# Moving the turn of the gated activations from TensorE and PSUM to VectorE 32×32 block transposes with a DRAM round trip, and rescheduling the tower loads around it

A Trainium2 kernel in raw Bass, reviewed for correctness before it was run.

## The reference

~~~python
import numpy as np
import jax
import jax.numpy as jnp
def _softmax(x, axis=-1):
    return jax.nn.softmax(x, axis=axis)
def _gelu(x):
    return jax.nn.gelu(x, approximate=True)
def _silu(x):
    return jax.nn.silu(x)
def _sigmoid(x):
    return jax.nn.sigmoid(x)
def _layernorm(x, axis=-1, eps=1e-05):
    m = jnp.mean(x, axis=axis, keepdims=True)
    v = jnp.var(x, axis=axis, keepdims=True)
    return (x - m) / jnp.sqrt(v + eps)
def _scatter_add(tgt, idx, src, axis=0):
    return tgt.at[idx].add(src)
def _segment_sum(src, seg, n):
    return jax.ops.segment_sum(src, seg, n)
kernel_name = 'mk_rec_standalone_d1_rec_r8_e4d2de'
def setup_inputs(seed: int=0):
    np.random.seed(seed)
    _w = jnp.asarray
    def _rec_inputs():
        import jax
        import jax.numpy as jnp
        _rk = jax.random.key(seed)
        r_x = -0.000292821 + 1.00034 * jax.random.normal(jax.random.fold_in(_rk, 1), (2048, 1024), jnp.float32)
        return r_x
    r_x = _rec_inputs()
    def _L0_rec_setup():
        import jax, jax.numpy as jnp
        import numpy as np
        B, D, H, E, T, HT = (512, 1024, 1024, 8, 4, 512)
        key = jax.random.key(seed)
        ks = jax.random.split(key, 5)
        s = lambda fan_in: 1.0 / np.sqrt(fan_in)
        x = jax.random.normal(ks[0], (B, D), dtype=jnp.float32)
        We = jax.random.uniform(ks[1], (E, H, D), dtype=jnp.float32, minval=-s(D), maxval=s(D))
        Wg = jax.random.uniform(ks[2], (T, E, D), dtype=jnp.float32, minval=-s(D), maxval=s(D))
        Wt1 = jax.random.uniform(ks[3], (T, HT, H), dtype=jnp.float32, minval=-s(H), maxval=s(H))
        Wt2 = jax.random.uniform(ks[4], (T, HT), dtype=jnp.float32, minval=-s(HT), maxval=s(HT))
        return {'x': x, 'We': We, 'Wg': Wg, 'Wt1': Wt1, 'Wt2': Wt2}
    _L0_rec_all = _L0_rec_setup()
    _L0_rec_in = {k: v for k, v in _L0_rec_all.items() if k in ('We', 'Wg', 'Wt1', 'Wt2')}
    del _L0_rec_all
    return {'r_x': r_x, 'L0_rec_We': _L0_rec_in['We'], 'L0_rec_Wg': _L0_rec_in['Wg'], 'L0_rec_Wt1': _L0_rec_in['Wt1'], 'L0_rec_Wt2': _L0_rec_in['Wt2']}
def reference(r_x, L0_rec_We, L0_rec_Wg, L0_rec_Wt1, L0_rec_Wt2):
    import jax
    import jax.numpy as jnp
    def _L0_rec_ref(x, We, Wg, Wt1, Wt2):
        import jax, jax.numpy as jnp
        import numpy as np
        B, D, H, E, T, HT = (512, 1024, 1024, 8, 4, 512)
        expert_out = jax.nn.relu(jnp.einsum('bd,ehd->bhe', x, We))
        gate = jax.nn.softmax(jnp.einsum('bd,ted->bet', x, Wg), axis=1)
        gated = jnp.einsum('bhe,bet->bht', expert_out, gate)
        h1 = jax.nn.relu(jnp.einsum('bht,tkh->bkt', gated, Wt1))
        out = jnp.einsum('bkt,tk->bt', h1, Wt2)
        return out
    y = _L0_rec_ref(r_x, L0_rec_We, L0_rec_Wg, L0_rec_Wt1, L0_rec_Wt2)
    return y
_drawn_inputs = setup_inputs
def setup_inputs(seed=0):
    import zlib
    import numpy as np
    out = dict(_drawn_inputs(seed))
    spreads = {}
    factors = {}
    for name, (base, spread) in spreads.items():
        noise = np.random.default_rng([zlib.crc32(name.encode()), seed]).standard_normal(out[name].shape)
        drawn = base * np.exp(spread * noise) if base else spread * noise
        out[name] = jnp.asarray(drawn.astype(out[name].dtype))
    for name, factor in factors.items():
        out[name] = (out[name] * factor).astype(out[name].dtype)
    return out
~~~

## The kernel before

This version passed the check below.

~~~python
from contextlib import ExitStack
import concourse.bass as bass
from concourse import mybir
F32 = mybir.dt.float32
F32R = mybir.dt.float32r
ALU = mybir.AluOpType
ACT = mybir.ActivationFunctionType
AX_X = mybir.AxisListType.X
P = 128
N = 512
PIECES = 4
def mmoe_kernel(nc, x, we, wg, wt1, wt2, out):
    CHUNKS, _, KT, ROWS = x.shape
    HALVES = 2
    EXPERTS = we.shape[0] // HALVES
    TASKS = wt1.shape[0]
    TILES = ROWS // P
    EXPERT_STEPS = EXPERTS * HALVES
    STEPS = EXPERT_STEPS + TASKS
    UNITS = STEPS * TILES
    TURNS = TASKS * TILES
    GATES = TASKS * EXPERTS
    KP = KT // PIECES
    KH = KT // 2
    we_rows = we.rearrange("s p k n -> (s p) (k n)")
    wt1_rows = wt1.rearrange("s p k n -> (s p) (k n)")
    x_rows = x.rearrange("c p k n -> (c p) (k n)")
    with ExitStack() as ctx:
        def sb(name, shape, dt=F32):
            return ctx.enter_context(nc.sbuf_tensor(name, shape, dt))
        def sem(name):
            return ctx.enter_context(nc.semaphore(name))
        raw = [sb(f"raw{h}", [P, KH, N]) for h in range(2)]
        x_high = sb("x_high", [P, KT, ROWS], F32R)
        x_low = sb("x_low", [P, KT, ROWS], F32R)
        slab_high = [sb(f"slab_high{b}", [P, KT, N], F32R) for b in range(2)]
        slab_low = [sb(f"slab_low{b}", [P, KT, N], F32R) for b in range(2)]
        gated = sb("gated", [P, TILES, TASKS, HALVES * N])
        x0_raw = gated[:, 0, :, :].rearrange("p t (a n) -> p (t a) n", n=ROWS)
        gt_high = [sb(f"gt_high{b}", [P, KT, P], F32R) for b in range(2)]
        gt_low = [sb(f"gt_low{b}", [P, KT, P], F32R) for b in range(2)]
        wg_raw = sb("wg_raw", [P, KT, GATES])
        wg_split = sb("wg_split", [P, KT, P], F32R)
        wt2_all = sb("wt2_all", [P, TASKS, N])
        ident = sb("ident", [P, P])
        fold = sb("fold", [2 * GATES, GATES])
        top = sb("top", [P, TURNS])
        shifted = sb("shifted", [P, TURNS, EXPERTS])
        expd = sb("expd", [P, TURNS, EXPERTS])
        total = sb("total", [P, TURNS])
        inv = sb("inv", [P, TURNS])
        gate = sb("gate", [P, TURNS, EXPERTS])
        result = sb("result", [P, TURNS])
        results = sb("results", [P, CHUNKS * TURNS])
        z = [ctx.enter_context(nc.psum_tensor(f"z{i}", [P, N], F32)) for i in range(TILES)]
        turn = [ctx.enter_context(nc.psum_tensor(f"turn{b}", [P, KT, P], F32)) for b in range(2)]
        parts_ps = turn[0][:, 0:ROWS // P, :].rearrange("p a b -> p (a b)")
        logits_ps = turn[1][:, 0, :].rearrange("p (g e) -> p g e", e=EXPERTS)
        parts = gated[0:2 * GATES, TILES - 1, 0, 0:ROWS].rearrange("g (i r) -> g i r", r=P)
        raw_in = [sem(f"raw_in{h}") for h in range(2)]
        x0_in = [sem(f"x0_in{q}") for q in range(PIECES)]
        wg_in = sem("wg_in")
        wt2_in = sem("wt2_in")
        ident_zero = sem("ident_zero")
        ident_made = sem("ident_made")
        wg_zero = sem("wg_zero")
        wg_high_made = sem("wg_high_made")
        wg_low_made = sem("wg_low_made")
        fold_made = sem("fold_made")
        high_made = sem("high_made")
        low_made = sem("low_made")
        x_high_made = sem("x_high_made")
        x_low_made = sem("x_low_made")
        chunk_begun = sem("chunk_begun")
        parts_done = sem("parts_done")
        parts_copied = sem("parts_copied")
        logits_done = sem("logits_done")
        shifted_made = sem("shifted_made")
        expd_made = sem("expd_made")
        chain = sem("chain")
        unit_done = sem("unit_done")
        relu_made = sem("relu_made")
        unit_read = sem("unit_read")
        turned = sem("turned")
        gt_high_made = sem("gt_high_made")
        gt_low_made = sem("gt_low_made")
        gathered = sem("gathered")
        stored = sem("stored")
        block = ctx.enter_context(nc.Block())
        @block.sync
        def _(sp):
            def load_half(src, row, h):
                return sp.dma_start(raw[h][:, :, :].rearrange("p k n -> p (k n)"),
                                    src[bass.ds(row, P), h * KH * N:(h + 1) * KH * N]).then_inc(raw_in[h], 16)
            def load(src, row, slabs_before):
                for h in range(2):
                    sp.wait_ge(low_made, (slabs_before - 1) * PIECES + 2 * (h + 1))
                    load_half(src, row, h)
            def slabs(c):
                with sp.Fori(1, EXPERT_STEPS) as j:
                    load(we_rows, j * P, c * STEPS + j)
                with sp.Fori(0, TASKS) as t:
                    load(wt1_rows, t * P, c * STEPS + EXPERT_STEPS + t)
            x0_flat = x0_raw.rearrange("p k n -> p (k n)")
            def load_x0(q):
                piece = slice(q * KP * ROWS, (q + 1) * KP * ROWS)
                sp.dma_start(x0_flat[:, piece], x_rows[0:P, piece]).then_inc(x0_in[q], 16)
            load_x0(0)
            load_half(we_rows, 0, 0)
            sp.dma_start(wg_raw[:, :, :], wg).then_inc(wg_in, 16)
            for q in range(1, PIECES):
                load_x0(q)
            load_half(we_rows, 0, 1)
            sp.dma_start(wt2_all[:, :, :], wt2.partition_broadcast(P)).then_inc(wt2_in, 16)
            with sp.Fori(0, CHUNKS - 1) as c:
                slabs(c)
                load(x_rows, (c + 1) * P, (c + 1) * STEPS)
                for h in range(2):
                    sp.wait_ge(x_low_made, (c + 1) * PIECES + 2 * (h + 1))
                    load_half(we_rows, 0, h)
            slabs(CHUNKS - 1)
            sp.wait_ge(gathered, CHUNKS)
            sp.dma_start(out, results[:, :]).then_inc(stored, 16)
            sp.wait_ge(stored, 16)
        def low_of(eng, low, high, value, q):
            return eng.tensor_tensor(low[:, q * KP:(q + 1) * KP, :], value,
                                     high[:, q * KP:(q + 1) * KP, :].bitcast(F32), ALU.subtract)
        def raw_piece(q):
            at = q * KP % KH
            return raw[q * KP // KH][:, at:at + KP, :]
        @block.gpsimd
        def _(pool):
            nc.gpsimd.memset(wg_split[:, :, 2 * GATES:].bitcast(F32), 0.0).then_inc(wg_zero, 1)
            nc.gpsimd.memset(ident[:, :], 0.0).then_inc(ident_zero, 1)
            pool.wait_ge(ident_zero, 1)
            nc.gpsimd.affine_select(out=ident[:, :], in_=ident[:, :], compare_op=ALU.not_equal, fill=1.0,
                                    base=0, pattern=[[-1, P]], channel_multiplier=1).then_inc(ident_made, 1)
            def slab_lows(s, b):
                for q in range(PIECES):
                    pool.wait_ge(high_made, s * PIECES + q + 1)
                    low_of(nc.gpsimd, slab_low[b], slab_high[b], raw_piece(q), q).then_inc(low_made, 1)
            def chunk_lows(c):
                with pool.Fori(0, STEPS // 2) as i:
                    for b in range(2):
                        slab_lows(c * STEPS + i * 2 + b, b)
            with pool.Fori(0, CHUNKS - 1) as c:
                chunk_lows(c)
                for q in range(PIECES):
                    pool.wait_ge(x_high_made, (c + 1) * PIECES + q + 1)
                    low_of(nc.gpsimd, x_low, x_high, raw_piece(q), q).then_inc(x_low_made, 1)
            chunk_lows(CHUNKS - 1)
        @block.scalar
        def _(act):
            def high_of(high, value, q):
                return nc.scalar.activation(high[:, q * KP:(q + 1) * KP, :], value, ACT.Copy)
            def half_loaded(h, n):
                act.wait_ge(raw_in[h], n * 16)
            def slab_highs(c, j, b, halves=(0, 1)):
                for h in halves:
                    half_loaded(h, c * (STEPS + 1) + j + 1)
                    for q in range(h * 2, h * 2 + 2):
                        high_of(slab_high[b], raw_piece(q), q).then_inc(high_made, 1)
            def next_x_highs(c, h):
                half_loaded(h, (c + 1) * (STEPS + 1))
                for q in range(h * 2, h * 2 + 2):
                    high_of(x_high, raw_piece(q), q).then_inc(x_high_made, 1)
            def relu(c, j, i):
                act.wait_ge(unit_done, c * UNITS + j * TILES + i + 1)
                nc.scalar.activation(z[i][:, :], z[i][:, :], ACT.Relu).then_inc(relu_made, 1)
            def round_turned(c, t, i):
                act.wait_ge(unit_done, c * UNITS + (EXPERT_STEPS + t) * TILES + i - 1)
                act.wait_ge(turned, c * TURNS + t * TILES + i + 1)
                nc.scalar.activation(gt_high[i % 2][:, :, :], turn[i % 2][:, :, :],
                                     ACT.Copy).then_inc(gt_high_made, 1)
            def experts(c):
                act.wait_ge(chunk_begun, c + 1)
                slab_highs(c, 1, 1)
                act.wait_ge(shifted_made, c + 1)
                nc.scalar.activation(expd[:, :, :], shifted[:, :, :], ACT.Exp).then_inc(expd_made, 1)
                for i in range(TILES):
                    relu(c, 0, i)
                with act.Fori(0, EXPERTS - 1) as e:
                    for half in range(HALVES):
                        j = e * HALVES + half + 1
                        act.wait_ge(unit_done, c * UNITS + j * TILES)
                        slab_highs(c, j + 1, half)
                        for i in range(TILES):
                            relu(c, j, i)
                j = EXPERT_STEPS - 1
                act.wait_ge(unit_done, c * UNITS + j * TILES)
                slab_highs(c, j + 1, 0)
                for i in range(TILES):
                    if i == TILES - 1:
                        round_turned(c, 0, 0)
                    relu(c, j, i)
            def towers(c, last):
                for t in range(TASKS):
                    j = EXPERT_STEPS + t
                    if t < TASKS - 1:
                        act.wait_ge(unit_done, c * UNITS + j * TILES)
                        slab_highs(c, j + 1, (j + 1) % 2)
                    for i in range(TILES):
                        if (t, i) < (TASKS - 1, TILES - 1):
                            round_turned(c, t + (i + 1) // TILES, (i + 1) % TILES)
                        if not last and t == TASKS - 2 and i >= TILES - 2:
                            next_x_highs(c, i - (TILES - 2))
                        if not last and t == TASKS - 1 and i < 2:
                            slab_highs(c + 1, 0, 0, halves=(i,))
            def x0_highs(q):
                act.wait_ge(x0_in[q], 16)
                high_of(x_high, x0_raw[:, q * KP:(q + 1) * KP, :], q).then_inc(x_high_made, 1)
            x0_highs(0)
            slab_highs(0, 0, 0, halves=(0,))
            act.wait_ge(wg_in, 16)
            nc.scalar.activation(wg_split[:, :, 0:GATES], wg_raw[:, :, :], ACT.Copy).then_inc(wg_high_made, 1)
            for q in range(1, PIECES):
                x0_highs(q)
            slab_highs(0, 0, 0, halves=(1,))
            with act.Fori(0, CHUNKS - 1) as c:
                experts(c)
                towers(c, last=False)
            experts(CHUNKS - 1)
            towers(CHUNKS - 1, last=True)
        @block.tensor
        def _(pe):
            def product(i, k, left_high, left_low, b):
                right_high, right_low = slab_high[b][:, k, :], slab_low[b][:, k, :]
                first = nc.tensor.matmul(z[i][:, :], left_high, right_high, start=(k == 0), stop=False)
                nc.tensor.matmul(z[i][:, :], left_high, right_low, start=False, stop=False)
                last = nc.tensor.matmul(z[i][:, :], left_low, right_high, start=False, stop=(k == KT - 1))
                return first, last
            def expert_product(i, k, b):
                rows = slice(i * P, (i + 1) * P)
                return product(i, k, x_high[:, k, rows], x_low[:, k, rows], b)
            def expert_unit(i, b):
                for k in range(KT):
                    _, last = expert_product(i, k, b)
                last.then_inc(unit_done, 1)
            def tower_unit(i, b):
                for k in range(KT):
                    _, last = product(i, k, gt_high[i % 2][:, k, :], gt_low[i % 2][:, k, :], b)
                last.then_inc(unit_done, 1)
            def slab_split(c, j, q=PIECES - 1):
                pe.wait_ge(low_made, (c * STEPS + j) * PIECES + q + 1)
            def x_split(c, q):
                pe.wait_ge(x_low_made, c * PIECES + q + 1)
            def bank_free(c, j, i):
                pe.wait_ge(unit_read, c * UNITS + j * TILES + i + 1)
            def gate_parts(c):
                x_split(c, PIECES - 1)
                for k in range(KT):
                    nc.tensor.matmul(parts_ps, wg_split[:, k, :], x_high[:, k, :], start=(k == 0), stop=False)
                    last = nc.tensor.matmul(parts_ps, wg_split[:, k, :], x_low[:, k, :],
                                            start=False, stop=(k == KT - 1))
                last.then_inc(parts_done, 1)
            def gate_logits(c):
                pe.wait_ge(parts_copied, c + 1)
                for i in range(TILES):
                    last = nc.tensor.matmul(turn[1][:, 0, i * GATES:(i + 1) * GATES], parts[:, i, :], fold[:, :],
                                            start=True, stop=True)
                last.then_inc(logits_done, 1)
            def first_step(c):
                for q in range(PIECES):
                    x_split(c, q)
                    slab_split(c, 0, q)
                    for i in range(TILES):
                        if q == 0:
                            bank_free(c, 0, i)
                        for k in range(q * KP, (q + 1) * KP):
                            first, last = expert_product(i, k, 0)
                            if (i, k) == (0, 0):
                                first.then_inc(chunk_begun, 1)
                        if q == PIECES - 1:
                            last.then_inc(unit_done, 1)
                    if q == 0:
                        gate_parts(c)
                    if q == 1:
                        gate_logits(c)
            def transposes(c, t, i):
                if t == 0:
                    pe.wait_ge(unit_read, c * UNITS + EXPERT_STEPS * TILES + i + 1)
                if (t, i) > (0, 1):
                    pe.wait_ge(gt_low_made, c * TURNS + t * TILES + i - 1)
                for k in range(KT):
                    last = nc.tensor.transpose(turn[i % 2][:, k, :], gated[:, i, t, k * P:(k + 1) * P],
                                               ident[:, :])
                last.then_inc(turned, 1)
            pe.wait_ge(ident_made, 1)
            pe.wait_ge(wg_zero, 1)
            pe.wait_ge(wg_low_made, 1)
            pe.wait_ge(fold_made, 1)
            with pe.Fori(0, CHUNKS) as c:
                first_step(c)
                with pe.Fori(0, EXPERTS - 1) as e:
                    for half in range(HALVES):
                        j = e * HALVES + half + 1
                        slab_split(c, j)
                        for i in range(TILES):
                            bank_free(c, j, i)
                            expert_unit(i, (half + 1) % 2)
                j = EXPERT_STEPS - 1
                slab_split(c, j)
                for i in range(TILES):
                    if i == TILES - 1:
                        transposes(c, 0, 0)
                    bank_free(c, j, i)
                    expert_unit(i, j % 2)
                for t in range(TASKS):
                    slab_split(c, EXPERT_STEPS + t)
                    for i in range(TILES):
                        if (t, i) < (TASKS - 1, TILES - 1):
                            transposes(c, t + (i + 1) // TILES, (i + 1) % TILES)
                        pe.wait_ge(gt_low_made, c * TURNS + t * TILES + i + 1)
                        bank_free(c, EXPERT_STEPS + t, i)
                        tower_unit(i, t % 2)
        @block.vector
        def _(dve):
            LINKS = 4
            def wide(v):
                return v[:, :].rearrange("p (g o) -> p g o", o=1).to_broadcast([P, TURNS, EXPERTS])
            def softmax(c):
                dve.wait_ge(parts_done, c + 1)
                nc.vector.tensor_copy(parts, parts_ps[0:2 * GATES, :].rearrange("g (i r) -> g i r", r=P)
                                      ).then_inc(parts_copied, 1)
                dve.wait_ge(logits_done, c + 1)
                nc.vector.tensor_reduce(top[:, :], logits_ps, AX_X, ALU.max).then_inc(chain, 1)
                dve.wait_ge(chain, c * LINKS + 1)
                nc.vector.tensor_tensor(shifted[:, :, :], logits_ps, wide(top),
                                        ALU.subtract).then_inc(shifted_made, 1)
                dve.wait_ge(expd_made, c + 1)
                nc.vector.tensor_reduce(total[:, :], expd[:, :, :], AX_X, ALU.add).then_inc(chain, 1)
                dve.wait_ge(chain, c * LINKS + 2)
                nc.vector.reciprocal(inv[:, :], total[:, :]).then_inc(chain, 1)
                dve.wait_ge(chain, c * LINKS + 3)
                nc.vector.tensor_tensor(gate[:, :, :], expd[:, :, :], wide(inv), ALU.mult).then_inc(chain, 1)
                dve.wait_ge(chain, c * LINKS + 4)
            def add_expert(c, j, e, half, i, first=False):
                dve.wait_ge(relu_made, c * EXPERT_STEPS * TILES + j * TILES + i + 1)
                if not first:
                    dve.wait_ge(unit_read, c * UNITS + (j - HALVES + 1) * TILES + i + 1)
                for t in range(TASKS):
                    acc = gated[:, i, t, half * N:(half + 1) * N]
                    g = gate[:, i * TASKS + t, bass.ds(e, 1)]
                    if first:
                        last = nc.vector.tensor_scalar(acc, z[i][:, :], g, None, ALU.mult)
                    else:
                        last = nc.vector.scalar_tensor_tensor(out=acc, in0=z[i][:, :], scalar=g, in1=acc,
                                                              op0=ALU.mult, op1=ALU.add)
                last.then_inc(unit_read, 1)
            def low_turned(c, t, i):
                dve.wait_ge(gt_high_made, c * TURNS + t * TILES + i + 1)
                nc.vector.tensor_tensor(gt_low[i % 2][:, :, :], turn[i % 2][:, :, :],
                                        gt_high[i % 2][:, :, :].bitcast(F32), ALU.subtract).then_inc(gt_low_made, 1)
            def head(c, t, i):
                dve.wait_ge(unit_done, c * UNITS + (EXPERT_STEPS + t) * TILES + i + 1)
                nc.vector.scalar_tensor_tensor(out=z[i][:, :], in0=z[i][:, :], scalar=0.0, in1=wt2_all[:, t, :],
                                               op0=ALU.max, op1=ALU.mult,
                                               accum_out=result[:, i * TASKS + t:i * TASKS + t + 1]
                                               ).then_inc(unit_read, 1)
            nc.vector.memset(results[:, :], 0.0).then_inc(unit_read, TILES)
            dve.wait_ge(ident_made, 1)
            nc.vector.tensor_tensor(fold[:, :], ident[0:2 * GATES, 0:GATES], ident[0:2 * GATES, GATES:2 * GATES],
                                    ALU.add).then_inc(fold_made, 1)
            def x0_low(q):
                dve.wait_ge(x_high_made, q + 1)
                low_of(nc.vector, x_low, x_high, x0_raw[:, q * KP:(q + 1) * KP, :], q).then_inc(x_low_made, 1)
            x0_low(0)
            dve.wait_ge(wg_high_made, 1)
            nc.vector.tensor_tensor(wg_split[:, :, GATES:2 * GATES], wg_raw[:, :, :],
                                    wg_split[:, :, 0:GATES].bitcast(F32), ALU.subtract).then_inc(wg_low_made, 1)
            for q in range(1, PIECES):
                x0_low(q)
            dve.wait_ge(wt2_in, 16)
            with dve.Fori(0, CHUNKS) as c:
                softmax(c)
                for half in range(HALVES):
                    for i in range(TILES):
                        add_expert(c, half, 0, half, i, first=True)
                with dve.Fori(1, EXPERTS - 1) as e:
                    for half in range(HALVES):
                        for i in range(TILES):
                            add_expert(c, e * HALVES + half, e, half, i)
                for half in range(HALVES):
                    for i in range(TILES):
                        if half == HALVES - 1 and i == TILES - 1:
                            low_turned(c, 0, 0)
                        add_expert(c, EXPERT_STEPS - HALVES + half, EXPERTS - 1, half, i)
                for t in range(TASKS):
                    for i in range(TILES):
                        if (t, i) < (TASKS - 1, TILES - 1):
                            low_turned(c, t + (i + 1) // TILES, (i + 1) % TILES)
                        head(c, t, i)
                dve.wait_ge(unit_read, (c + 1) * UNITS + TILES)
                nc.vector.tensor_copy(results[:, bass.ds(c * TURNS, TURNS)], result[:, :]).then_inc(gathered, 1)
def kernel(r_x, L0_rec_We, L0_rec_Wg, L0_rec_Wt1, L0_rec_Wt2):
    import numpy as np
    import concourse.bacc as bacc
    from concourse.bass_utils import run_bass_kernel_spmd
    rows, width = np.shape(r_x)
    experts, hidden, _ = np.shape(L0_rec_We)
    tasks, tower, _ = np.shape(L0_rec_Wt1)
    kt, ht, chunks, halves = width // 128, hidden // 128, rows // 512, hidden // 512
    arrays = {
        "x": np.asarray(r_x).reshape(chunks, 512, kt, 128).transpose(0, 3, 2, 1),
        "we": np.asarray(L0_rec_We).reshape(experts * halves, 512, kt, 128).transpose(0, 3, 2, 1),
        "wg": np.asarray(L0_rec_Wg).reshape(tasks * experts, kt, 128).transpose(2, 1, 0),
        "wt1": np.asarray(L0_rec_Wt1).reshape(tasks, tower, ht, 128).transpose(0, 3, 2, 1),
        "wt2": np.asarray(L0_rec_Wt2),
    }
    arrays = {n: np.ascontiguousarray(a) for n, a in arrays.items()}
    nc = bacc.Bacc("TRN2", target_bir_lowering=False, num_devices=1)
    args = [nc.dram_tensor(n, a.shape, mybir.dt.from_np(a.dtype), kind="ExternalInput").ap()
            for n, a in arrays.items()]
    out = nc.dram_tensor("out", (128, rows // 128 * tasks), F32, kind="ExternalOutput").ap()
    by_name = dict(zip(arrays, args))
    mmoe_kernel(nc, by_name["x"], by_name["we"], by_name["wg"], by_name["wt1"], by_name["wt2"], out)
    got = run_bass_kernel_spmd(nc, [arrays], core_ids=[0]).results[0]["out"]
    return got.reshape(128, rows // 128, tasks).transpose(1, 0, 2).reshape(rows, tasks)
~~~

## The change

The tower products need each gated tile with its hidden dimension on the partitions. This version takes that turn off TensorE: VectorE transposes the 32×32 blocks of `gated` in place, and SP stores them to a DRAM scratch `blocks` and loads them back into `gt_raw` in partition order. `wt1` is permuted on the host so that its partition and k order matches the blocks. The turns run a few units ahead of the tower products, with SP interleaving the block traffic and the slab loads, and the DMA scratch is reduced to make room for `gt_raw`.

~~~diff
--- before.py
+++ after.py
@@ -7,8 +7,9 @@
 ACT = mybir.ActivationFunctionType
 AX_X = mybir.AxisListType.X
 P = 128
 N = 512
+B = 32
 PIECES = 4
 def mmoe_kernel(nc, x, we, wg, wt1, wt2, out):
     CHUNKS, _, KT, ROWS = x.shape
     HALVES = 2
@@ -36,14 +37,15 @@
         slab_high = [sb(f"slab_high{b}", [P, KT, N], F32R) for b in range(2)]
         slab_low = [sb(f"slab_low{b}", [P, KT, N], F32R) for b in range(2)]
         gated = sb("gated", [P, TILES, TASKS, HALVES * N])
         x0_raw = gated[:, 0, :, :].rearrange("p t (a n) -> p (t a) n", n=ROWS)
+        gt_raw = [sb(f"gt_raw{b}", [P, P // B, KT, B]) for b in range(2)]
         gt_high = [sb(f"gt_high{b}", [P, KT, P], F32R) for b in range(2)]
         gt_low = [sb(f"gt_low{b}", [P, KT, P], F32R) for b in range(2)]
         wg_raw = sb("wg_raw", [P, KT, GATES])
         wg_split = sb("wg_split", [P, KT, P], F32R)
         wt2_all = sb("wt2_all", [P, TASKS, N])
-        ident = sb("ident", [P, P])
+        ident = sb("ident", [2 * GATES, 2 * GATES])
         fold = sb("fold", [2 * GATES, GATES])
         top = sb("top", [P, TURNS])
         shifted = sb("shifted", [P, TURNS, EXPERTS])
         expd = sb("expd", [P, TURNS, EXPERTS])
@@ -51,12 +53,12 @@
         inv = sb("inv", [P, TURNS])
         gate = sb("gate", [P, TURNS, EXPERTS])
         result = sb("result", [P, TURNS])
         results = sb("results", [P, CHUNKS * TURNS])
+        blocks = nc.dram_tensor("blocks", (TURNS, P, HALVES * N), F32).ap()
         z = [ctx.enter_context(nc.psum_tensor(f"z{i}", [P, N], F32)) for i in range(TILES)]
-        turn = [ctx.enter_context(nc.psum_tensor(f"turn{b}", [P, KT, P], F32)) for b in range(2)]
-        parts_ps = turn[0][:, 0:ROWS // P, :].rearrange("p a b -> p (a b)")
-        logits_ps = turn[1][:, 0, :].rearrange("p (g e) -> p g e", e=EXPERTS)
+        parts_ps = ctx.enter_context(nc.psum_tensor("parts_ps", [P, ROWS], F32))
+        logits_ps = ctx.enter_context(nc.psum_tensor("logits_ps", [P, TURNS, EXPERTS], F32))
         parts = gated[0:2 * GATES, TILES - 1, 0, 0:ROWS].rearrange("g (i r) -> g i r", r=P)
         raw_in = [sem(f"raw_in{h}") for h in range(2)]
         x0_in = [sem(f"x0_in{q}") for q in range(PIECES)]
         wg_in = sem("wg_in")
@@ -81,13 +83,18 @@
         unit_done = sem("unit_done")
         relu_made = sem("relu_made")
         unit_read = sem("unit_read")
         turned = sem("turned")
+        blocks_out = [sem(f"blocks_out{b}") for b in range(2)]
+        blocks_in = [sem(f"blocks_in{b}") for b in range(2)]
         gt_high_made = sem("gt_high_made")
         gt_low_made = sem("gt_low_made")
         gathered = sem("gathered")
         stored = sem("stored")
         block = ctx.enter_context(nc.Block())
+        X_HIGHS = (2 * TILES + 2, 2 * TILES + 3)
+        FIRST_SLAB_LOADS = (3 * TILES, 3 * TILES + 1)
+        FIRST_SLAB_HIGHS = (3 * TILES + 1, 3 * TILES + 2)
         @block.sync
         def _(sp):
             def load_half(src, row, h):
                 return sp.dma_start(raw[h][:, :, :].rearrange("p k n -> p (k n)"),
@@ -95,13 +102,40 @@
             def load(src, row, slabs_before):
                 for h in range(2):
                     sp.wait_ge(low_made, (slabs_before - 1) * PIECES + 2 * (h + 1))
                     load_half(src, row, h)
-            def slabs(c):
+            def blocks_to_dram(c, u):
+                sp.wait_ge(turned, c * TURNS + u + 1)
+                sp.dma_start(blocks[u], gated[:, u % TILES, u // TILES, :]).then_inc(blocks_out[u % 2], 16)
+            def blocks_to_partitions(c, u):
+                sp.wait_ge(blocks_out[u % 2], (c * (TURNS // 2) + u // 2 + 1) * 16)
+                if u >= 2:
+                    sp.wait_ge(gt_low_made, c * TURNS + u - 1)
+                for r in range(P // B):
+                    sp.dma_start(gt_raw[u % 2][r * B:(r + 1) * B, :, :, :].rearrange("h q k i -> h q (k i)"),
+                                 blocks[u].rearrange("(q h) (r c) -> r h q c", h=B, r=P // B)[r]
+                                 ).then_inc(blocks_in[u % 2], 16)
+            def chunk(c, last):
                 with sp.Fori(1, EXPERT_STEPS) as j:
                     load(we_rows, j * P, c * STEPS + j)
-                with sp.Fori(0, TASKS) as t:
-                    load(wt1_rows, t * P, c * STEPS + EXPERT_STEPS + t)
+                load(wt1_rows, 0, c * STEPS + EXPERT_STEPS)
+                for v in range(1 - TILES, TURNS):
+                    if 0 <= v + 2 < TURNS:
+                        blocks_to_partitions(c, v + 2)
+                    if v + 3 < TURNS:
+                        blocks_to_dram(c, v + 3)
+                    t, h = (v + TILES - 1) // TILES, (v + TILES - 1) % TILES
+                    if h < 2:
+                        if t + 1 < TASKS:
+                            sp.wait_ge(low_made, (c * STEPS + EXPERT_STEPS + t) * PIECES + 2 * (h + 1))
+                            load_half(wt1_rows, (t + 1) * P, h)
+                        elif not last:
+                            sp.wait_ge(low_made, (c * STEPS + EXPERT_STEPS + t) * PIECES + 2 * (h + 1))
+                            load_half(x_rows, (c + 1) * P, h)
+                    if not last and v in FIRST_SLAB_LOADS:
+                        h = FIRST_SLAB_LOADS.index(v)
+                        sp.wait_ge(x_low_made, (c + 1) * PIECES + 2 * (h + 1))
+                        load_half(we_rows, 0, h)
             x0_flat = x0_raw.rearrange("p k n -> p (k n)")
             def load_x0(q):
                 piece = slice(q * KP * ROWS, (q + 1) * KP * ROWS)
                 sp.dma_start(x0_flat[:, piece], x_rows[0:P, piece]).then_inc(x0_in[q], 16)
@@ -112,14 +146,10 @@
                 load_x0(q)
             load_half(we_rows, 0, 1)
             sp.dma_start(wt2_all[:, :, :], wt2.partition_broadcast(P)).then_inc(wt2_in, 16)
             with sp.Fori(0, CHUNKS - 1) as c:
-                slabs(c)
-                load(x_rows, (c + 1) * P, (c + 1) * STEPS)
-                for h in range(2):
-                    sp.wait_ge(x_low_made, (c + 1) * PIECES + 2 * (h + 1))
-                    load_half(we_rows, 0, h)
-            slabs(CHUNKS - 1)
+                chunk(c, last=False)
+            chunk(CHUNKS - 1, last=True)
             sp.wait_ge(gathered, CHUNKS)
             sp.dma_start(out, results[:, :]).then_inc(stored, 16)
             sp.wait_ge(stored, 16)
         def low_of(eng, low, high, value, q):
@@ -133,9 +163,9 @@
             nc.gpsimd.memset(wg_split[:, :, 2 * GATES:].bitcast(F32), 0.0).then_inc(wg_zero, 1)
             nc.gpsimd.memset(ident[:, :], 0.0).then_inc(ident_zero, 1)
             pool.wait_ge(ident_zero, 1)
             nc.gpsimd.affine_select(out=ident[:, :], in_=ident[:, :], compare_op=ALU.not_equal, fill=1.0,
-                                    base=0, pattern=[[-1, P]], channel_multiplier=1).then_inc(ident_made, 1)
+                                    base=0, pattern=[[-1, 2 * GATES]], channel_multiplier=1).then_inc(ident_made, 1)
             def slab_lows(s, b):
                 for q in range(PIECES):
                     pool.wait_ge(high_made, s * PIECES + q + 1)
                     low_of(nc.gpsimd, slab_low[b], slab_high[b], raw_piece(q), q).then_inc(low_made, 1)
@@ -166,13 +196,13 @@
                     high_of(x_high, raw_piece(q), q).then_inc(x_high_made, 1)
             def relu(c, j, i):
                 act.wait_ge(unit_done, c * UNITS + j * TILES + i + 1)
                 nc.scalar.activation(z[i][:, :], z[i][:, :], ACT.Relu).then_inc(relu_made, 1)
-            def round_turned(c, t, i):
-                act.wait_ge(unit_done, c * UNITS + (EXPERT_STEPS + t) * TILES + i - 1)
-                act.wait_ge(turned, c * TURNS + t * TILES + i + 1)
-                nc.scalar.activation(gt_high[i % 2][:, :, :], turn[i % 2][:, :, :],
-                                     ACT.Copy).then_inc(gt_high_made, 1)
+            def round_turned(c, u):
+                act.wait_ge(unit_done, c * UNITS + EXPERT_STEPS * TILES + u - 1)
+                act.wait_ge(blocks_in[u % 2], (c * (TURNS // 2) + u // 2 + 1) * (P // B) * 16)
+                nc.scalar.activation(gt_high[u % 2][:, :, :].rearrange("p k (q i) -> p q k i", i=B),
+                                     gt_raw[u % 2][:, :, :, :], ACT.Copy).then_inc(gt_high_made, 1)
             def experts(c):
                 act.wait_ge(chunk_begun, c + 1)
                 slab_highs(c, 1, 1)
                 act.wait_ge(shifted_made, c + 1)
@@ -189,24 +219,23 @@
                 j = EXPERT_STEPS - 1
                 act.wait_ge(unit_done, c * UNITS + j * TILES)
                 slab_highs(c, j + 1, 0)
                 for i in range(TILES):
-                    if i == TILES - 1:
-                        round_turned(c, 0, 0)
                     relu(c, j, i)
+                    if i == TILES - 2:
+                        round_turned(c, 0)
             def towers(c, last):
-                for t in range(TASKS):
-                    j = EXPERT_STEPS + t
-                    if t < TASKS - 1:
+                for u in range(TURNS):
+                    if u + 1 < TURNS:
+                        round_turned(c, u + 1)
+                    j = EXPERT_STEPS + u // TILES
+                    if u % TILES == 0 and j + 1 < STEPS:
                         act.wait_ge(unit_done, c * UNITS + j * TILES)
                         slab_highs(c, j + 1, (j + 1) % 2)
-                    for i in range(TILES):
-                        if (t, i) < (TASKS - 1, TILES - 1):
-                            round_turned(c, t + (i + 1) // TILES, (i + 1) % TILES)
-                        if not last and t == TASKS - 2 and i >= TILES - 2:
-                            next_x_highs(c, i - (TILES - 2))
-                        if not last and t == TASKS - 1 and i < 2:
-                            slab_highs(c + 1, 0, 0, halves=(i,))
+                    if not last and u in X_HIGHS:
+                        next_x_highs(c, X_HIGHS.index(u))
+                    if not last and u in FIRST_SLAB_HIGHS:
+                        slab_highs(c + 1, 0, 0, halves=(FIRST_SLAB_HIGHS.index(u),))
             def x0_highs(q):
                 act.wait_ge(x0_in[q], 16)
                 high_of(x_high, x0_raw[:, q * KP:(q + 1) * KP, :], q).then_inc(x_high_made, 1)
             x0_highs(0)
@@ -248,16 +277,16 @@
                 pe.wait_ge(unit_read, c * UNITS + j * TILES + i + 1)
             def gate_parts(c):
                 x_split(c, PIECES - 1)
                 for k in range(KT):
-                    nc.tensor.matmul(parts_ps, wg_split[:, k, :], x_high[:, k, :], start=(k == 0), stop=False)
-                    last = nc.tensor.matmul(parts_ps, wg_split[:, k, :], x_low[:, k, :],
+                    nc.tensor.matmul(parts_ps[:, :], wg_split[:, k, :], x_high[:, k, :], start=(k == 0), stop=False)
+                    last = nc.tensor.matmul(parts_ps[:, :], wg_split[:, k, :], x_low[:, k, :],
                                             start=False, stop=(k == KT - 1))
                 last.then_inc(parts_done, 1)
             def gate_logits(c):
                 pe.wait_ge(parts_copied, c + 1)
                 for i in range(TILES):
-                    last = nc.tensor.matmul(turn[1][:, 0, i * GATES:(i + 1) * GATES], parts[:, i, :], fold[:, :],
+                    last = nc.tensor.matmul(logits_ps[:, i * TASKS:(i + 1) * TASKS, :], parts[:, i, :], fold[:, :],
                                             start=True, stop=True)
                 last.then_inc(logits_done, 1)
             def first_step(c):
                 for q in range(PIECES):
@@ -275,18 +304,8 @@
                     if q == 0:
                         gate_parts(c)
                     if q == 1:
                         gate_logits(c)
-            def transposes(c, t, i):
-                if t == 0:
-                    pe.wait_ge(unit_read, c * UNITS + EXPERT_STEPS * TILES + i + 1)
-                if (t, i) > (0, 1):
-                    pe.wait_ge(gt_low_made, c * TURNS + t * TILES + i - 1)
-                for k in range(KT):
-                    last = nc.tensor.transpose(turn[i % 2][:, k, :], gated[:, i, t, k * P:(k + 1) * P],
-                                               ident[:, :])
-                last.then_inc(turned, 1)
-            pe.wait_ge(ident_made, 1)
             pe.wait_ge(wg_zero, 1)
             pe.wait_ge(wg_low_made, 1)
             pe.wait_ge(fold_made, 1)
             with pe.Fori(0, CHUNKS) as c:
@@ -300,17 +319,13 @@
                             expert_unit(i, (half + 1) % 2)
                 j = EXPERT_STEPS - 1
                 slab_split(c, j)
                 for i in range(TILES):
-                    if i == TILES - 1:
-                        transposes(c, 0, 0)
                     bank_free(c, j, i)
                     expert_unit(i, j % 2)
                 for t in range(TASKS):
                     slab_split(c, EXPERT_STEPS + t)
                     for i in range(TILES):
-                        if (t, i) < (TASKS - 1, TILES - 1):
-                            transposes(c, t + (i + 1) // TILES, (i + 1) % TILES)
                         pe.wait_ge(gt_low_made, c * TURNS + t * TILES + i + 1)
                         bank_free(c, EXPERT_STEPS + t, i)
                         tower_unit(i, t % 2)
         @block.vector
@@ -322,11 +337,11 @@
                 dve.wait_ge(parts_done, c + 1)
                 nc.vector.tensor_copy(parts, parts_ps[0:2 * GATES, :].rearrange("g (i r) -> g i r", r=P)
                                       ).then_inc(parts_copied, 1)
                 dve.wait_ge(logits_done, c + 1)
-                nc.vector.tensor_reduce(top[:, :], logits_ps, AX_X, ALU.max).then_inc(chain, 1)
+                nc.vector.tensor_reduce(top[:, :], logits_ps[:, :, :], AX_X, ALU.max).then_inc(chain, 1)
                 dve.wait_ge(chain, c * LINKS + 1)
-                nc.vector.tensor_tensor(shifted[:, :, :], logits_ps, wide(top),
+                nc.vector.tensor_tensor(shifted[:, :, :], logits_ps[:, :, :], wide(top),
                                         ALU.subtract).then_inc(shifted_made, 1)
                 dve.wait_ge(expd_made, c + 1)
                 nc.vector.tensor_reduce(total[:, :], expd[:, :, :], AX_X, ALU.add).then_inc(chain, 1)
                 dve.wait_ge(chain, c * LINKS + 2)
@@ -346,12 +361,19 @@
                     else:
                         last = nc.vector.scalar_tensor_tensor(out=acc, in0=z[i][:, :], scalar=g, in1=acc,
                                                               op0=ALU.mult, op1=ALU.add)
                 last.then_inc(unit_read, 1)
-            def low_turned(c, t, i):
-                dve.wait_ge(gt_high_made, c * TURNS + t * TILES + i + 1)
-                nc.vector.tensor_tensor(gt_low[i % 2][:, :, :], turn[i % 2][:, :, :],
-                                        gt_high[i % 2][:, :, :].bitcast(F32), ALU.subtract).then_inc(gt_low_made, 1)
+            def turn_blocks(c, u):
+                if u < TILES:
+                    dve.wait_ge(unit_read, c * UNITS + (EXPERT_STEPS + 1) * TILES + u)
+                part = gated[:, u % TILES, u // TILES, :]
+                nc.vector.transpose(part, part).then_inc(turned, 1)
+            def low_turned(c, u):
+                dve.wait_ge(gt_high_made, c * TURNS + u + 1)
+                rows = "p k (q i) -> p q k i"
+                nc.vector.tensor_tensor(gt_low[u % 2][:, :, :].rearrange(rows, i=B), gt_raw[u % 2][:, :, :, :],
+                                        gt_high[u % 2][:, :, :].bitcast(F32).rearrange(rows, i=B),
+                                        ALU.subtract).then_inc(gt_low_made, 1)
             def head(c, t, i):
                 dve.wait_ge(unit_done, c * UNITS + (EXPERT_STEPS + t) * TILES + i + 1)
                 nc.vector.scalar_tensor_tensor(out=z[i][:, :], in0=z[i][:, :], scalar=0.0, in1=wt2_all[:, t, :],
                                                op0=ALU.max, op1=ALU.mult,
@@ -381,16 +403,19 @@
                         for i in range(TILES):
                             add_expert(c, e * HALVES + half, e, half, i)
                 for half in range(HALVES):
                     for i in range(TILES):
-                        if half == HALVES - 1 and i == TILES - 1:
-                            low_turned(c, 0, 0)
                         add_expert(c, EXPERT_STEPS - HALVES + half, EXPERTS - 1, half, i)
-                for t in range(TASKS):
-                    for i in range(TILES):
-                        if (t, i) < (TASKS - 1, TILES - 1):
-                            low_turned(c, t + (i + 1) // TILES, (i + 1) % TILES)
-                        head(c, t, i)
+                        if half == HALVES - 1:
+                            if i >= 2:
+                                low_turned(c, i - 2)
+                            turn_blocks(c, i)
+                for u in range(TURNS):
+                    head(c, u // TILES, u % TILES)
+                    if u + 2 < TURNS:
+                        low_turned(c, u + 2)
+                    if u + 4 < TURNS:
+                        turn_blocks(c, u + 4)
                 dve.wait_ge(unit_read, (c + 1) * UNITS + TILES)
                 nc.vector.tensor_copy(results[:, bass.ds(c * TURNS, TURNS)], result[:, :]).then_inc(gathered, 1)
 def kernel(r_x, L0_rec_We, L0_rec_Wg, L0_rec_Wt1, L0_rec_Wt2):
     import numpy as np
@@ -403,13 +428,15 @@
     arrays = {
         "x": np.asarray(r_x).reshape(chunks, 512, kt, 128).transpose(0, 3, 2, 1),
         "we": np.asarray(L0_rec_We).reshape(experts * halves, 512, kt, 128).transpose(0, 3, 2, 1),
         "wg": np.asarray(L0_rec_Wg).reshape(tasks * experts, kt, 128).transpose(2, 1, 0),
-        "wt1": np.asarray(L0_rec_Wt1).reshape(tasks, tower, ht, 128).transpose(0, 3, 2, 1),
+        "wt1": np.asarray(L0_rec_Wt1).reshape(tasks, tower, 4, ht, 32).transpose(0, 2, 4, 3, 1
+                                              ).reshape(tasks, 128, ht, tower),
         "wt2": np.asarray(L0_rec_Wt2),
     }
     arrays = {n: np.ascontiguousarray(a) for n, a in arrays.items()}
-    nc = bacc.Bacc("TRN2", target_bir_lowering=False, num_devices=1)
+    nc = bacc.Bacc("TRN2", target_bir_lowering=False, num_devices=1,
+                   dynamic_dma_scratch_size=1024)
     args = [nc.dram_tensor(n, a.shape, mybir.dt.from_np(a.dtype), kind="ExternalInput").ap()
             for n, a in arrays.items()]
     out = nc.dram_tensor("out", (128, rows // 128 * tasks), F32, kind="ExternalOutput").ap()
     by_name = dict(zip(arrays, args))
~~~

## The check

The check is the build for the chip, then a run in the instruction-level simulator with its race detector on. The run must end, and the outputs must be finite and agree with the reference within bounds. The ways it can end:

A. it passes
B. a data race: two accesses to the same memory (SBUF, PSUM or DRAM) that nothing orders, a PSUM bank conflict among them
C. a semaphore race: a wait that different increments can meet, or an increment or clear that is not ordered with a wait and can change what the wait sees
D. deadlock or hang: instructions wait on each other for ever, whether the build finds the cycle, the simulator stops, or the run times out
E. NaN or inf turns up in an output or on the way
F. wrong values: finite, but they differ from the reference by more than the check allows
G. a read of memory that was never written or still holds another tile's data, or an access out of bounds
H. the build refuses the kernel: no space, an operand or instruction that the hardware rules do not allow, or a check of the builder such as low-precision accumulation
I. the chip stops the program with an error

## The review, before the run

Constants: CHUNKS 4, TILES 4, TASKS 4, EXPERT_STEPS 16, STEPS 20, UNITS 80, TURNS 16, PIECES 4.

**Layout.** The block transpose gives `blocks[u][32q+r, 32m+b] = G[32q+b, 32m+r]`. The four loads then give `gt_raw[32r+h, q, k, i] = G[32q+i, 256r+32k+h]`. The host permutation of `wt1` puts hidden index 256r+32k+h at partition 32r+h, slice k. The two agree. The Trainium skill ("VectorE: DVE Perf Modes") confirms that the VectorE transpose works on 32×32 blocks only.

**Space.** SBUF comes to about 215.4 KiB per partition. That exceeds the usual 208 KiB but fits if the reduced scratch is 1 KiB. PSUM uses six banks. The 3-D matmul output `logits_ps[:, i * TASKS:(i + 1) * TASKS, :]` holds 32 elements, matching `fold`; a strict shape check in the builder is a small risk. The patterns in `low_turned` need three free dimensions, which fits.

**Buffers in flight.**
- `gt_raw[u % 2]` is reloaded after `gt_low_made` reaches turn u−2: safe.
- `gt_high` waits for `unit_done` of unit u−2: safe.
- `gt_low` is rewritten after `head(u)` for turn u+2: safe.
- `blocks_in` rises by 4×16 per turn, and its wait asks for the whole 64: safe.
- `fold` still waits for `ident_made`, and PE waits for `fold_made`: safe.

**`unit_read`, the place that deserves the least trust.** Only VectorE increments it: 4 from the `results` memset, then 1 per `add_expert` or `head`. After `add_expert` for step 15, tile i, in chunk 0, it stands at 4 + 15·4 + i + 1 = 65 + i. The old PE `transposes` waited for exactly that: `EXPERT_STEPS * TILES + i + 1`.

The new `turn_blocks` runs on VectorE directly after that `add_expert` and says `dve.wait_ge(unit_read, c * UNITS + (EXPERT_STEPS + 1) * TILES + u)`. For u = 0 this is 68, while the count is 65. The next three increments come from `add_expert` for tiles 1 to 3, which follow this wait in the same in-order VectorE stream. No other engine increments `unit_read`, so the wait can never be met.

The rest then stops:
- SP waits for `turned` ≥ 1 in `blocks_to_dram`.
- ACT performs at most the relus of tiles 0 to 2, then waits for `blocks_in[0]` in `round_turned(c, 0)`.
- PE runs out of released banks, or stops on `gt_low_made`.

This happens in chunk 0, before any tower product. The correct target is `EXPERT_STEPS * TILES + u + 1`.

**A second fault, later in time.** In `chunk`, v runs from −3 to 15, so `t, h = (v + TILES - 1) // TILES, ...` reaches t = 4 at v = 13 and 14. There `elif not last` loads the x halves again, after the first-slab load of half 0. `raw_in` then runs one load ahead. In the next chunk, `load(we_rows, j * P, ...)` with j = 1 waits for the same `low_made` values (82 and 84 after chunk 0), so it writes `raw[h]` with the extra x DMA possibly still in flight. The Trainium skill ("DMA: Bandwidth & Descriptors") says that a shared queue does not order DMA completion. That would be a data race and wrong slab data, but the run stops before reaching it.

**Before the stuck wait.** The gate softmax and the expert products of chunk 0 change only in where `parts_ps` and `logits_ps` live. Their waits are unchanged, so no earlier race shows.

**Numerics.** The high and low split is unchanged.

Chances: A 2%, B 5%, C 2%, D 82%, E 0%, F 1%, G 1%, H 7%, I 0%.

Forecast: D

## The result

The version deadlocked.

~~~text
DeadlockException: Deadlock detected!
simulate(): machine quiescent with 8 timeline(s) still parked — deadlock:
  core 0 I-117: parked on SemWait { wait: SyncWait { sync_type: semaphore, id: 128, ant_name: Some("turned"), wait_mode: sem_ge_reg, wait_value: None, wait_reg: Some("SP_tmp_114") }, receive_overhead_ns: 0 }
  core 0 I-1777: parked on SemWait { wait: SyncWait { sync_type: semaphore, id: 134, ant_name: Some("gt_low_made"), wait_mode: sem_ge_reg, wait_value: None, wait_reg: Some("PE_tmp_1773") }, receive_overhead_ns: 12 }
  core 0 I-2640: parked on SemWait { wait: SyncWait { sync_type: semaphore, id: 127, ant_name: Some("unit_read"), wait_mode: sem_ge_reg, wait_value: None, wait_reg: Some("DVE_tmp_2637") }, receive_overhead_ns: 7 }
  core 0 I-2642: parked on DeviceAcquire { device: Engine { engine: DVE, component: WAIT_STAGE }, role: OTHER, parts: DeviceParts { mask: 65535, mode: 0 } }
  core 0 I-613: parked on SemWait { wait: SyncWait { sync_type: semaphore, id: 114, ant_name: Some("high_made"), wait_mode: sem_ge_reg, wait_value: None, wait_reg: Some("Pool_tmp_610") }, receive_overhead_ns: 35 }
  core 0 I-615: parked on DeviceAcquire { device: Engine { engine: Pool, component: WAIT_STAGE }, role: OTHER, parts: DeviceParts { mask: 65535, mode: 0 } }
  core 0 I-873: parked on SemWait { wait: SyncWait { sync_type: semaphore, id: 131, ant_name: Some("blocks_in0"), wait_mode: sem_ge_reg, wait_value: None, wait_reg: Some("Activation_tmp_870") }, receive_overhead_ns: 8 }
  core 0 I-875: parked on DeviceAcquire { device: Engine { engine: Activation, component: WAIT_STAGE }, role: OTHER, parts: DeviceParts { mask: 65535, mode: 0 } }
  Core 0: DVE waits for an instruction of its own.
  The program has branches, so an instruction said to be still to come may never run.
  Core 0: DVE is stuck at I-2640 (StreamTranspose, kernel.py:369): unit_read (Sem127) is 65 and must be >= 68. DVE I-2332 (TensorScalarPtr, kernel.py:360) adds 1 on each pass of its loop, and DVE is stuck in that loop at I-2640; 39 more instructions would add to it.
  Core 0: SP is stuck at I-117 (DMACopy, kernel.py:108): turned (Sem128) is 0 and must be >= 1. DVE I-2640 (StreamTranspose, kernel.py:369) would add 1, but DVE is stuck at it; 15 more instructions would add to it.
  Core 0: PL is stuck at I-613 (TensorTensor, kernel.py:156): high_made (Sem114) is 68 and must be >= 69. ACT I-732 (Activation, kernel.py:185) adds 1 on each pass of its loop, and ACT is stuck in that loop at I-873; 59 more instructions would add to it.
[cut]
~~~

## Why

**The fault.** It is the wait in `turn_blocks`: `dve.wait_ge(unit_read, c * UNITS + (EXPERT_STEPS + 1) * TILES + u)`. For chunk 0 and u = 0 the target is 17·4 + 0 = 68, which is the tool's "must be >= 68".

**The count at that point.** Only VectorE increments `unit_read`.
- The memset of `results` adds `TILES` = 4.
- Expert steps 0 to 14 add four each, which is 60.
- `add_expert` for step 15, tile 0, adds one.

The total is 65, the value in "unit_read (Sem127) is 65".

**Code order on VectorE.** In its second half (step 15) the last expert loop runs `add_expert(...)` and, after it, `turn_blocks(c, i)` for each tile. The waiter is the transpose of turn 0. The three increments that would lift 65 to 68 belong to `add_expert` for tiles 1, 2 and 3, which come later in the same in-order stream. VectorE therefore waits for its own later instructions: "DVE waits for an instruction of its own."

**The other engines follow.**
- SP is in `blocks_to_dram`, waiting for `turned` ≥ 1, which the parked transpose would give.
- ACT does the relus of tiles 0 to 2 and then, in `round_turned(c, 0)`, waits for `blocks_in[0]`, which needs SP.
- Pool waits for `high_made` 69. Seventeen slabs give 68, and the next slab's rounding comes after `round_turned` in ACT's order.
- PE waits for `gt_low_made`. Its `bank_free` targets for step 15 are 61 to 64, all met at 65, so it finishes the expert units and stops before the first tower unit.

**Where the wrong number lies.** The removed `transposes` on PE waited, for t = 0 in chunk 0, for `EXPERT_STEPS * TILES + i + 1`, which is 65 + i: the count just after tile i of step 15. The new target is 68 + u, larger by `TILES - 1`. For u = 1 to 3 it asks for 69 to 71, while all the expert adds together reach only 68. Beyond that, the increments come from `head`, later still.

**Smallest repair (not run).** Write `c * UNITS + EXPERT_STEPS * TILES + u + 1`. Then each of the chunk's first four transposes, the ones that wait at all, waits exactly for the `add_expert` just before it, whose last write carries the increment. This keeps the ordering between that add and the in-place transpose, so it cures the wait and does not merely silence it.

Moving the transposes behind all four adds would not be enough. ACT issues the relu of tile 3 after `round_turned(c, 0)`, which needs turn 0, and the add of tile 3 needs that relu.

**Not involved.** The host permutation of `wt1`, the `gt_raw` layout, the separate `parts_ps` and `logits_ps` banks and the smaller DMA scratch play no part in this stop. The build reached the simulator with them.

**Not settled.** Turn 0 and everything that depends on it were not run: the block layout, the DRAM round trip, the tower products and the chunk change. By reading, `chunk` issues an extra load of the x halves at v = 13 and 14, because `elif not last` is also taken at t = 4. `FIRST_SLAB_LOADS` is already under way by then, and the next chunk's first load waits for the same `low_made` values. The one-line repair leaves this in place, so it may not be enough to pass.

## On a chip

The chip would hang too: by the code, VectorE's in-order stream waits for a count that only its own later instructions raise. The Trainium skill ("Debugging Trainium Hangs") lists an unsatisfiable set of semaphore waits as a cause of hangs, and such a run ends at the execution timeout. No chip run is shown.

## The review in hindsight

The review was right. The deciding step was counting every increment of `unit_read` up to the new wait, "For u = 0 this is 68, while the count is 65", and then seeing that "the next three increments come from `add_expert` for tiles 1 to 3, which follow this wait in the same in-order VectorE stream." Comparing the target with the one in the removed `transposes` confirmed it. Both numbers appear in the tool's message.

Two small gaps remain. "PE runs out of released banks, or stops on `gt_low_made`" was left open, though the `bank_free` targets of step 15 are 61 to 64 and were met at 65, so only `gt_low_made` was possible. The review saw that ACT stops in `round_turned(c, 0)` after the relus of tiles 0 to 2, but did not say that this order limits how the fault can be repaired. The second fault it names, the extra x loads, was not reached by this run and is neither confirmed nor refuted.

## What to carry to other kernels

When a step moves from one engine to another, recompute each wait's target at its new place in that engine's order. If the engine is the only one that increments the semaphore, the target must not exceed the sum of the increments that precede the wait in code order. Count the initial credits, here the `TILES` from the memset, exactly once, and check the target against the first trip with real numbers.
